# A change to a kernel

A Trainium2 kernel in raw Bass. Each change is traced through the code before it is run; then its result is given, and at the end why.

## The inputs

The reference program's inputs, by name, type and shape:

~~~text
x: float32 [2, 512, 128]
ctx_1024: float32 [2, 77, 128]
L0_xattn_in_proj_w: float32 [384, 128]
L0_xattn_in_proj_b: float32 [384]
L0_xattn_out_w: float32 [128, 128]
L0_xattn_out_b: float32 [128]
L0_xattn_score_w: float32 [1, 128]
L0_xattn_score_b: float32 [1]
L1_xattn_WQ1: float32 [128, 128]
L1_xattn_WK1: float32 [128, 128]
L1_xattn_WV1: float32 [128, 128]
L1_xattn_WQ2: float32 [128, 128]
L1_xattn_WK2: float32 [128, 128]
L1_xattn_WV2: float32 [128, 128]
L1_xattn_W_ff1: float32 [128, 512]
L1_xattn_b_ff1: float32 [512]
L1_xattn_W_ff2: float32 [512, 128]
L1_xattn_b_ff2: float32 [128]
L1_xattn_g1: float32 [128]
L1_xattn_be1: float32 [128]
L1_xattn_g2: float32 [128]
L1_xattn_be2: float32 [128]
L1_xattn_g3: float32 [128]
L1_xattn_be3: float32 [128]
L2_xattn_ln1_g: float32 [128]
L2_xattn_ln1_b: float32 [128]
L2_xattn_sa_wq: float32 [128, 128]
L2_xattn_sa_bq: float32 [128]
L2_xattn_sa_wk: float32 [128, 128]
L2_xattn_sa_bk: float32 [128]
L2_xattn_sa_wv: float32 [128, 128]
L2_xattn_sa_bv: float32 [128]
L2_xattn_sa_wo: float32 [128, 128]
L2_xattn_sa_bo: float32 [128]
L2_xattn_ln2_g: float32 [128]
L2_xattn_ln2_b: float32 [128]
L2_xattn_ca_wq: float32 [128, 128]
L2_xattn_ca_bq: float32 [128]
L2_xattn_ca_wk: float32 [128, 128]
L2_xattn_ca_bk: float32 [128]
L2_xattn_ca_wv: float32 [128, 128]
L2_xattn_ca_bv: float32 [128]
L2_xattn_ca_wo: float32 [128, 128]
L2_xattn_ca_bo: float32 [128]
L2_xattn_ln3_g: float32 [128]
L2_xattn_ln3_b: float32 [128]
L2_xattn_fc1_w: float32 [128, 512]
L2_xattn_fc1_b: float32 [512]
L2_xattn_fc2_w: float32 [512, 128]
L2_xattn_fc2_b: float32 [128]
L3_xattn_ln1_g: float32 [128]
L3_xattn_ln1_b: float32 [128]
L3_xattn_ln2_g: float32 [128]
L3_xattn_ln2_b: float32 [128]
L3_xattn_ln3_g: float32 [128]
L3_xattn_ln3_b: float32 [128]
L3_xattn_a1_wq: float32 [128, 128]
L3_xattn_a1_wk: float32 [128, 128]
L3_xattn_a1_wv: float32 [128, 128]
L3_xattn_a1_wo: float32 [128, 128]
L3_xattn_a1_bo: float32 [128]
L3_xattn_a2_wq: float32 [128, 128]
L3_xattn_a2_wk: float32 [128, 128]
L3_xattn_a2_wv: float32 [128, 128]
L3_xattn_a2_wo: float32 [128, 128]
L3_xattn_a2_bo: float32 [128]
L3_xattn_ff_w1: float32 [128, 1024]
L3_xattn_ff_b1: float32 [1024]
L3_xattn_ff_w2: float32 [512, 128]
L3_xattn_ff_b2: float32 [128]
L3_xattn_d_q1: float32 [1]
L3_xattn_d_k1: float32 [1]
L3_xattn_d_v1: float32 [1]
L3_xattn_d_w1: float32 [1]
L3_xattn_d_q2: float32 [1]
L3_xattn_d_k2: float32 [1]
L3_xattn_d_v2: float32 [1]
L3_xattn_d_w2: float32 [1]
~~~

## The kernel

This version passes the check below. Parts that the changes do not touch are left out, as marked.

~~~python
from contextlib import ExitStack
import numpy as np
import concourse.bass as bass
from concourse import mybir
F32 = mybir.dt.float32
BF16 = mybir.dt.bfloat16
F16 = mybir.dt.float16
I16 = mybir.dt.int16
ALU = mybir.AluOpType
ACT = mybir.ActivationFunctionType
AX = mybir.AxisListType.X
P = 128
D = 128
B, N, M = 2, 512, 77
H = 16
DH = D // H
QB = N // P
T = B * QB
NT = B * N
U = B * H
TOPK = 10
FF = 512
FC = FF // P
# ... lines 24 to 30 left out
ONE_SCALE = float(np.float32(1.0) / np.sqrt(np.float32(D)))
# ... lines 32 to 43 left out
SPREAD = ["L1_xattn_g1", "L1_xattn_be1", "L1_xattn_g2", "L1_xattn_be2", "L1_xattn_g3", "L1_xattn_be3",
          "L2_xattn_sa_bv", "L1_xattn_b_ff2", "L2_xattn_sa_bo", "L2_xattn_ca_bo", "L2_xattn_fc2_b",
          "L3_xattn_a1_bo", "L3_xattn_a2_bo", "L3_xattn_ff_b2"]
BIAS = {"L1.ff": "L1_xattn_b_ff2", "L2.ca0": "L2_xattn_sa_bo", "L2.co": "L2_xattn_ca_bo", "L2.ff": "L2_xattn_fc2_b",
# ... lines 48 to 50 left out
DQ1, DK1, DV1, DW1, DQ2, DK2, DV2, DW2, SCORE_B = range(9)
SQUARE = ["L1_xattn_WK2", "L1_xattn_WV2", "L2_xattn_ca_wk", "L2_xattn_ca_wv", "L3_xattn_a2_wk", "L3_xattn_a2_wv",
# ... lines 53 to 55 left out
          "L3_xattn_a1_wq", "L3_xattn_a1_wk", "L3_xattn_a1_wv", "L3_xattn_a1_wo",
          "L3_xattn_a2_wq", "L3_xattn_a2_wo"]
SQUARE_LOAD = 6
BANDS = 4
V = H // BANDS
BAND = P // BANDS
VW = DH + 1
def spare_row(v):
    return BAND - 1 - DH * v
# ... lines 65 to 70 stand in the diff
FLAT_BLOCKS = -(-FLAT // P)
FLAT_ROUND_BEHIND, FLAT_KEYS_BEHIND, FLAT_VALUES_BEHIND = 2, 3, 4
STOP = 3
def flat_pieces():
    for h in range(H):
        m = 0
        while m < M:
            block, p = divmod(h * M + m, P)
            n = min(M - m, P - p)
            yield h, m, n, block, p
            m += n
# ... lines 82 to 86 left out
def build(nc, ins, out, stop=99):
    ctx = ExitStack()
    with ctx:
        def sb(name, shape, dt=F32):
            return ctx.enter_context(nc.sbuf_tensor(name, shape, dt))
        sems = {}
        families = {
            "one": (["L1.sa", "L1.ca"], dict(s=T, exp=T, t=T, pt=T, o=T, m=T, x=T)),
            "heads": (["L2.sa", "L2.ca"], dict(sc=4 * T, max=4 * T, maxT=B * V, qs=B * V, s=8 * T, e=8 * T,
                                               pv=4 * T, o=B * V, ot=B * V, out=B * V)),
# ... lines 97 to 111 left out
        def S(name):
            name = shared.get(name, (name, 0))[0]
            if name not in sems:
                sems[name] = ctx.enter_context(nc.semaphore(name.replace(".", "_")))
            return sems[name]
# ... lines 117 to 128 left out
        W = {n: wsq[:, i, :] for i, n in enumerate(SQUARE)}
# ... lines 130 to 133 left out
        ident, ident16 = sb("ident", [P, P]), sb("ident16", [P, P], BF16)
# ... lines 135 to 144 left out
        no_weight = sb("no_weight", [P, BAND], BF16)
        e_buf = sb("e_buf", [P, 2, 2048])
        t_buf = sb("t_buf", [P, 2, 2048], BF16)
        pt_buf = sb("pt_buf", [P, 2, 512])
# ... lines 149 to 155 stand in the diff
        gel = sb("gel", [P, 2, N])
        st = sb("st", [P, T, 6])
        mv = sb("mv", [P, T, 2])
        rstd = sb("rstd", [P, T])
# ... lines 160 to 167 left out
        q_stack = sb("q_stack", [P, U * N], BF16)
        k_stack = sb("k_stack", [P, U * N], BF16)
        sders = sb("sders", [P, 16])
# ... lines 171 to 185 left out
        l0_pt = e_buf[0:M, 1, 1024:1024 + B * H * TOPK]
        l0_od = e_buf[:, 1, 1536:1536 + B * H * TOPK].rearrange("p (b h q) -> p b h q", b=B, h=H)
        l0_ot = sb("l0_ot", [P, B, TOPK])
        l0_ao = sb("l0_ao", [TOPK, B, D])
        q_int, k_int = q_stack[:, 0:NT], q_stack[:, NT:2 * NT]
        k_band = q_stack[:, 2 * NT:6 * NT].rearrange("p (v n) -> p v n", v=V)
        v_band = q_stack[:, 6 * NT:10 * NT].rearrange("p (t b h c) -> p t b h c", b=B, h=H, c=BAND)
# ... lines 193 to 201 stand in the diff
        q_shift = k_stack[:, 0:8 * NT].bitcast(F32).rearrange("p (b v n) -> p b v n", b=B, v=V)
        neg_max = k_stack[:, 8 * NT:16 * NT].bitcast(F32)
        v_one = sb("v_one", [P, QB, B, H, VW])
        e_ring = [e_buf[:, i // 2, i % 2 * NT:(i % 2 + 1) * NT].rearrange("p (j n) -> p j n", j=2) for i in range(4)]
        e_ring += [t_buf[:, i, :].bitcast(F32).rearrange("p (j n) -> p j n", j=2) for i in range(2)]
        o_sb = v_rows[:, :, :].rearrange("p (k t) d -> p k (t d)", k=2)
        ps = ctx.enter_context(nc.psum_tensor("ps", [P, 8, 512], F32))
        ps_flat = ps[:, :, :].rearrange("p b c -> p (b c)")
        def tile(a, i):
            return a[:, i * P:(i + 1) * P]
        def col(name, k=0):
            return cols[:, COL[name] + k:COL[name] + k + 1]
# ... lines 214 to 217 left out
        def half(a, i):
            return a[:, i * N:(i + 1) * N]
# ... lines 220 to 231 left out
        def ln_turn(name, k):
            if name in ("L1.ln3", "L2.ln1"):
                return B * ln_index["L1.ln3"] + 2 * k + (1 if name == "L1.ln3" else 2)
            return B * ln_index[name] + k + 1
# ... lines 236 to 245 stand in the diff
            return pair, g // V, g % V, qb
        final, final_each = {0: ("L0.x", QB), 1: ("L1.ln3.x", 1), 2: ("L2.ff.x", 1)}.get(stop, ("L3.ff.x", 1))
        block = ctx.enter_context(nc.Block())
        @block.sync
        def _(sp):
# ... lines 251 to 271 left out
            sp.wait_ge(S("L3.vflat.base"), 1)
            sp.wait_ge(S("ctx.quant"), 2)
            for h, m, n, block, p in flat_pieces():
                sp.dma_start(v_flat[p:p + n, :, block, h * DH:(h + 1) * DH], vc3[m:m + n, :, h * DH:(h + 1) * DH]
                             ).then_inc(S("L3.vflat"), 16)
            if stop >= 3:
                for n in range(PAIRS):
                    done, value = turned(n)
                    sp.wait_ge(S("ints.rounded"), 2 * (n + 1))
                    if n >= TURNING:
                        sp.wait_ge(S("ints.pt"), n - TURNING + 1)
# ... lines 283 to 296 left out
        def _(pool):
# ... lines 298 to 341 left out
            def rstds_of(name, k):
                r = rstd[:, k * QB:(k + 1) * QB]
                pool.wait_ge(S("ln.mv"), ln_turn(name, k))
                pool.tensor_scalar(r, mv[:, k * QB:(k + 1) * QB, 1], EPS, None, ALU.add).then_inc(S("ln.ve"), 1)
                pool.wait_ge(S("ln.ve"), ln_turn(name, k))
                pool.tensor_tensor(r, r, minus_half[:, :], ALU.pow).then_inc(S("ln.rstd"), 1)
# ... lines 348 to 352 left out
            def add_bias(name, free, k, halves):
                pool.wait_ge(S(free), count(*free.rsplit(".", 1)) + halves)
                bias = spread[:, SPREAD.index(BIAS[name]), :].unsqueeze(1).broadcast_to([P, QB, D])
                pool.tensor_tensor(half_rows(x, k), half_rows(x, k), bias, ALU.add).then_inc(S("add.biased"), 1)
# ... lines 357 to 372 left out
            if stop >= 1:
# ... lines 374 to 378 left out
                for h in range(B):
                    pool.wait_ge(S("L1.ln2.x"), count("L1.ln2", "x") + h + 1)
                    bias = spread[:, SPREAD.index(BIAS["L1.ff"]), :].unsqueeze(1).broadcast_to([P, QB, D])
# ... lines 382 to 410 left out
            def shift_pairs():
                def shift(n):
                    c = 2 * (n % 8)
                    pool.wait_ge(S("ints.nm"), n + 1)
                    pool.tensor_scalar(stats[:, 1, c:c + 2], stats[:, 0, c:c + 2], sders[:, 8:9], None, ALU.mult
                                       ).then_inc(S("ints.m"), 1)
                def rounded(n):
                    pool.wait_ge(S("ints.recip"), n // 2 + 1)
                    if n >= TURNING:
                        pool.wait_ge(*turned(n - TURNING))
                    for j in range(2):
                        c = 2 * (n % 8) + j
                        pool.tensor_scalar(t_rows[n % TURNING][:, j, :], e_ring[n % len(e_ring)][:, j, :],
                                          stats[:, 2, c:c + 1], 0.0, ALU.mult, ALU.add).then_inc(S("ints.rounded"), 1)
                for n in range(PAIRS + ROUND_BEHIND):
                    if n < PAIRS:
# ... lines 427 to 434 stand in the diff
                                       ).then_inc(S("cross.scaled"), 1)
            for layer in ("L2", "L3"):
                for k in range(3):
                    if stop >= int(layer[1]):
                        name, added = f"{layer}.ln{k + 1}", f"{layer}.{('ca0', 'co', 'ff')[k]}"
                        if name == "L3.ln1":
# ... lines 441 to 447 stand in the diff
                                add_bias(added, f"{name}.xh", h, B)
                        if layer == "L2" and k == 0:
                            diagonals()
                        if layer == "L2" and k == 1 and stop >= 3:
                            pool.wait_ge(S("heads.pv"), count("L2.sa", "pv") + 4 * T)
                            pool.memset(v_band[:, :, :, :, :], 0.0).then_inc(S("L3.v.base"), 1)
                    if layer == "L3" and k == 0 and stop >= 3:
                        shift_pairs()
                    if layer == "L3" and k == 1 and stop >= 3:
# ... lines 457 to 466 stand in the diff
                    turn_half(src, ready, k, each)
            def project(name, w, k, bank):
                return pe.matmul(ps[:, bank, :], w, half(xT, k), start=True, stop=True)
            def qkv(name, wq, wk, wv, k):
                pe.wait_ge(S("state.T"), state(name, k))
                project(name, wq, k, 2 + k).then_inc(S(f"{name}.q.mm"), 1)
                project(name, wk, k, 4 + k).then_inc(S(f"{name}.k.mm"), 1)
# ... lines 474 to 477 left out
            def single_attention(name, q_ready, q_count, keys, width, values, causal, between={}):
                def scores(i):
                    if i >= 2:
                        pe.wait_ge(S("one.exp"), count(name, "exp") + i - 1)
                    n = width(i)
                    mm = pe.matmul(ps[:, 2 + i % 2, 0:n], tile(qT, i), keys(i), start=True, stop=not causal)
                    if causal:
                        mm = pe.matmul(ps[:, 2 + i % 2, n - P:n], ident16[:, :], hide_q[:, :], start=False, stop=True)
                    mm.then_inc(S("one.s"), 1)
                def turn(i):
                    pe.wait_ge(S("one.exp"), count(name, "exp") + i + 1)
# ... lines 489 to 495 left out
                def outputs(i):
                    pe.wait_ge(S("one.pt"), count(name, "pt") + i + 1)
                    if i >= 2:
                        pe.wait_ge(S("one.x"), count(name, "x") + i - 1)
                    n = width(i)
                    for c in range(0, n, P):
                        w = min(P, n - c)
                        mm = pe.matmul(ps[:, 6 + i % 2, 0:P], pt_buf[0:w, i % 2, c:c + P], values(i, c // P),
                                       start=(c == 0), stop=(c + P >= n))
                    mm.then_inc(S("one.o"), 1)
# ... lines 506 to 515 left out
            def out_rows(name, w2, k):
                pe.wait_ge(S("ff.hid"), count(name, "hid") + FC * (k + 1))
# ... lines 518 to 522 left out
            def feed_forward(name, w1, w2):
                pe.wait_ge(S("ffw.loaded"), 96)
                for n in range(B * FC):
                    k, c = divmod(n, FC)
                    if c == 0:
                        pe.wait_ge(S("state.T"), state(name, k))
                    if n >= 4:
                        pe.wait_ge(S("ff.hid"), count(name, "hid") + n - 3)
                    pe.matmul(ps[:, HIDDEN[n % 4], :], tile(w1, c), half(xT, k), start=True, stop=True
                              ).then_inc(S("ff.h"), 1)
                    if c == 0 and k >= 1:
                        out_rows(name, w2, k - 1)
                out_rows(name, w2, B - 1)
            def gated_feed_forward(name, w1, w2):
# ... lines 537 to 542 stand in the diff
                        pe.wait_ge(S("ff.hid"), count(name, "hid") + n - 1)
                    pe.matmul(ps[:, HIDDEN[2 * (n % 2)], :], tile(w1, c), half(xT, k), start=True, stop=True)
                    pe.matmul(ps[:, HIDDEN[2 * (n % 2) + 1], :], tile(w1, FC + c), half(xT, k), start=True, stop=True
                              ).then_inc(S("ff.h"), 1)
                for k in range(B):
                    out_rows(name, w2, k)
# ... lines 549 to 561 stand in the diff
                for j in range(BANDS):
                    r = slice(BAND * j, BAND * (j + 1))
                    mm = pe.matmul(ps[:, 4 * (i % 2) + j, 0:n], qT[r, at:at + P], keys(r), start=True, stop=not causal)
                if causal:
# ... lines 566 to 577 left out
            def head_outputs(name, blocks, rows, keys, values, ready, each):
                def scores(m):
                    g, kb = divmod(m, blocks)
                    b, v = divmod(g, V)
                    for pair in range(2):
                        n = 2 * m + pair
                        slot = n % 3
                        pe.wait_ge(S("heads.qs"), count(name, "qs") + max(g + 1, 2 * slot + 2))
                        if n >= 3:
                            pe.wait_ge(S("heads.e"), count(name, "e") + n - 2)
                        for j in (2 * pair, 2 * pair + 1):
                            r = slice(BAND * j, BAND * (j + 1))
                            mm = pe.matmul(ps[0:rows, 2 * slot + j % 2, 0:N - kb * P], keys(b, v, r, kb),
                                           q_shift[r, b, v, kb * P:N], start=True, stop=True)
                        mm.then_inc(S("heads.s"), 1)
                def outputs(m):
                    g, kb = divmod(m, blocks)
                    b, v = divmod(g, V)
                    pe.wait_ge(S(ready), count(*ready.rsplit(".", 1)) + each * (m + 1))
                    if m == 0:
                        pe.wait_ge(S("heads.qs"), count(name, "qs") + B * V)
                    if kb == 0 and g >= 1:
                        pe.wait_ge(S("heads.o"), count(name, "o") + g)
                    for j in range(BANDS):
                        e = e_ring[(2 * m + j // 2) % len(e_ring)]
                        mm = pe.matmul(ps[BAND * j:BAND * j + VW, 6, kb * P:N], values(b, v, j, kb),
                                       e[0:rows, j % 2, 0:N - kb * P], start=(kb == 0), stop=(kb == blocks - 1))
                    mm.then_inc(S("heads.pv"), 1)
# ... lines 606 to 622 left out
            def cross():
                def scores(i):
                    if i >= 2:
                        pe.wait_ge(S("cross.sub"), i - 1)
                    for g, (h0, n) in enumerate(CROSS_GROUPS):
                        mm = pe.matmul(ps[:, 3 * (i % 2) + g, 0:n * M], tile(q_int, i), km3[:, i // QB, h0:h0 + n, :],
                                       start=True, stop=True)
                    mm.then_inc(S("cross.s"), 1)
                def outputs(i):
                    b, t = divmod(i, QB)
                    pe.wait_ge(S("cross.keys"), i + 1)
                    for c in range(FLAT_BLOCKS):
                        mm = pe.matmul(ps[:, 6 + b, t * P:(t + 1) * P], v_flat[:, b, c, :],
# ... lines 636 to 648 stand in the diff
                for t in range(QB):
                    mm = pe.transpose(ps[:, k, t * P:(t + 1) * P], x[:, k * QB + t, :], ident[:, :])
                mm.then_inc(S("L0.turned"), 1)
            pe.wait_ge(S("cols.loaded"), 16)
            pe.transpose(ps[:, 2, 0:NCOL], col_rows[:, :], ident[0:NCOL, 0:NCOL]).then_inc(S("cols.turned"), 1)
# ... lines 654 to 665 left out
            pe.wait_ge(S("L0.xT"), B)
            for b in range(B):
                mm = pe.matmul(ps[0:2, 4, :], z3[:, 1 - b:3 - b], half(xT, b), start=(b == 0), stop=(b == 1))
            mm.then_inc(S("L0.scores"), 1)
# ... lines 670 to 676 left out
            for layer, (wk, wv, bv) in enumerate(ctx_w):
                bank = (5, 6, 7, 0)[layer]
# ... lines 679 to 760 left out
            if stop >= 2:
# ... lines 762 to 792 left out
                pe.wait_ge(S("L2.ca.q"), B)
# ... lines 794 to 801 left out
            if stop >= 3:
# ... lines 803 to 805 left out
                pe.wait_ge(S("L3.ints"), 3 * B)
                def int_scores(n):
                    pair, b, v, qb = pair_of(n)
                    if n >= 3:
                        pe.wait_ge(S("ints.exp"), 2 * (n - 2))
# ... lines 811 to 814 left out
                    mm.then_inc(S("ints.s"), 1)
                def int_outputs(n):
                    pair, b, v, qb = pair_of(n)
                    pe.wait_ge(S("ints.pt"), n + 1)
                    if n == PAIRS // B:
                        pe.wait_ge(S("state.T"), state("L3.ca0", 0))
                    if n % (PAIRS // B) == 0:
                        for band in range(BANDS):
                            pe.matmul(ps[BAND * band:BAND * (band + 1), 7, :], no_weight[:, :], half(k_int, b),
                                      start=True, stop=False)
                    for kb in range(QB):
                        for j in range(2):
                            band = 2 * pair + j
                            c = (j * QB + kb) * P
                            mm = pe.matmul(ps[BAND * band:BAND * (band + 1), 7, qb * P:(qb + 1) * P],
                                           v_band[:, kb, b, V * band + v, :], t_keys[n % len(t_keys)][:, c:c + P],
# ... lines 831 to 861 stand in the diff
                    act.wait_ge(S(mm), k + 1)
                    if bias is None:
                        copy(half(dst, k), ps[:, bank + k, :], sem)
                    else:
                        act.activation(half(dst, k), ps[:, bank + k, :], ACT.Identity, bias=bias).then_inc(S(sem), 1)
            def single_attention(name, width):
                for i in range(T + 1):
                    if i < T:
# ... lines 870 to 872 left out
                        act.activation(e_buf[:, i % 2, 0:width(i)], ps[:, 2 + i % 2, 0:width(i)], ACT.Exp,
                                       bias=stats[:, 1, i:i + 1], scale=ONE_SCALE, accum_out=stats[:, 2, i:i + 1]
                                       ).then_inc(S("one.exp"), 1)
# ... lines 876 to 882 left out
            def hidden(name, func, bias):
                for n in range(B * FC):
                    k, c = divmod(n, FC)
                    act.wait_ge(S("ff.h"), count(name, "h") + n + 1)
                    act.activation(half(hid[:, c, :], k), ps[:, HIDDEN[n % 4], :], func, bias=col(bias, c)
                                   ).then_inc(S("ff.hid"), 1)
            def head_exps(name, blocks, rows):
                for n in range(2 * B * V * blocks):
                    kb = n // 2 % blocks
                    act.wait_ge(S("heads.s"), count(name, "s") + n + 1)
                    if n >= len(e_ring):
                        act.wait_ge(S("heads.pv"), count(name, "pv") + (n - len(e_ring)) // 2 + 1)
# ... lines 895 to 897 left out
            def cross():
                def rounded(i):
                    act.wait_ge(S("cross.scaled"), i + 1)
                    if i >= len(flat_rows):
                        act.wait_ge(*turned(PAIRS + i - len(flat_rows)))
# ... lines 903 to 918 stand in the diff
            act.wait_ge(S("wT.turned"), 1)
            copy(wT[:, :, :].rearrange("p t d -> p (t d)"), ps[:, 3, :], "wT.made")
            act.wait_ge(S("cols.made"), 1)
            for layer, bias in enumerate((col("L0_xattn_in_proj_b", 1), None, col("L2_xattn_ca_bk"), None)):
                act.wait_ge(S("ctx.mm"), layer + 1)
                src = ps[:, (5, 6, 7, 0)[layer], 0:B * M]
                if bias is None:
                    copy(kc[:, layer, :], src, "ctx.k")
                else:
                    act.activation(kc[:, layer, :], src, ACT.Identity, bias=bias).then_inc(S("ctx.k"), 1)
            act.wait_ge(S("L0.picked"), 1)
            copy(l0_xs[:, :], ps[:, 3, 0:B * TOPK], "L0.picked.sb")
            act.wait_ge(S("L0.sub"), 1)
            act.activation(l0_p, l0_p, ACT.Exp, scale=HEAD_SCALE).then_inc(S("L0.exp"), 1)
# ... lines 933 to 945 left out
            if stop >= 2:
                for k in range(B):
                    state_out("L2.sa", col("L2_xattn_ln1_g"), col("L2_xattn_ln1_b"), [k])
                    act.wait_ge(S("L2.sa.q.mm"), k + 1)
                    act.activation(half(qT, k), ps[:, 2 + k, :], ACT.Identity, scale=HEAD_SCALE, bias=bq_scaled[:, :]
                                   ).then_inc(S("L2.sa.qk"), 1)
# ... lines 952 to 956 left out
                for v in range(V):
                    act.activation(k1[:, v, :], kT[:, :], ACT.Identity, scale=band_mask[:, v:v + 1],
                                   bias=band_one[:, v:v + 1]).then_inc(S("L2.sa.ones"), 1)
                head_exps("L2.sa", QB, P)
                state_out("L2.ca0")
                state_out("L2.ca", col("L2_xattn_ln2_g"), col("L2_xattn_ln2_b"))
                project_out(qT, "L2.ca.q.mm", 2, "L2.ca.qraw", col("L2_xattn_ca_bq"))
                head_exps("L2.ca", 1, M)
                state_out("L2.co")
                state_out("L2.ff", col("L2_xattn_ln3_g"), col("L2_xattn_ln3_b"))
# ... lines 967 to 975 stand in the diff
                        act.wait_ge(S("ints.rounded"), 2 * (n - len(e_ring) + 1))
                    for j in range(2):
                        c = 2 * (n % 8) + j
                        act.activation(e_ring[n % len(e_ring)][:, j, :], ps[:, 2 * (n % 3) + j, :], ACT.Exp,
                                       bias=stats[:, 1, c:c + 1], scale=sders[:, 8:9],
# ... lines 981 to 988 stand in the diff
                    c = n % FC
                    act.wait_ge(S("L3.ff.h"), count("L3.ff", "h") + n + 1)
                    if n >= 2:
                        act.wait_ge(S("L3.ff.hid"), count("L3.ff", "hid") + n - 1)
                    act.activation(gel[:, n % 2, :], ps[:, HIDDEN[2 * (n % 2) + 1], :], ACT.Gelu,
                                   bias=col("L3_xattn_ff_b1", FC + c)).then_inc(S("L3.ff.gel"), 1)
        @block.vector
        def _(dve):
# ... lines 997 to 1001 left out
            def moments(name, k, ready, each):
                dve.wait_ge(S(ready), count(*ready.rsplit(".", 1)) + each * (k + 1))
                for t in range(k * QB, (k + 1) * QB):
                    ins = dve.bn_stats(st[:, t, :], x[:, t, :])
                then(ins)
                for t in range(k * QB, (k + 1) * QB):
                    ins = dve.bn_aggr(mv[:, t, :], st[:, t, :])
                ins.then_inc(S("ln.mv"), 1)
            def normal(name, k, to=None):
                dve.wait_ge(S("ln.rstd"), ln_turn(name, k))
                for t in range(k * QB, (k + 1) * QB):
                    ins = dve.tensor_scalar(xh[:, t, :], x[:, t, :], mv[:, t, 0:1], rstd[:, t:t + 1],
                                            ALU.subtract, ALU.mult)
                ins.then_inc(S(f"{name}.xh"), 1)
                if to is not None:
                    dve.wait_ge(S(f"{name}.xh"), count(name, "xh") + k + 1)
                    dve.tensor_tensor(half_rows(x, k), half_rows(xh, k),
                                      spread[:, to, :].unsqueeze(1).broadcast_to([P, QB, D]), ALU.mult
                                      ).then_inc(S(f"{name}.scaled"), 1)
            def norm(name, ready, each, to=None):
                for k in range(B):
# ... lines 1023 to 1028 stand in the diff
                    dve.wait_ge(S(f"{name}.biased"), count(name, "biased") + k + 1)
                    dve.tensor_tensor(half_rows(x, k), bank_rows(bank + k), half_rows(x, k), ALU.add
                                      ).then_inc(S(f"{name}.x"), 1)
            def single_attention(name, width):
                for i in range(T + 2):
# ... lines 1034 to 1041 left out
                    if i >= 2:
# ... lines 1043 to 1045 left out
                        dve.wait_ge(S("one.exp"), count(name, "exp") + j + 1)
# ... lines 1047 to 1050 left out
            def rotate(dst, raw, swapped, scale, sem, turn):
# ... lines 1052 to 1054 left out
                dve.tensor_tensor(half(dst[0], dst[1]), a, b, ALU.add).then_inc(S(sem), 1)
# ... lines 1056 to 1058 left out
            def quantise(dst, src, tmp, recip_step):
                in_steps(src, tmp, recip_step)
                return dve.tensor_scalar(dst, tmp, MAGIC, None, ALU.subtract)
# ... lines 1062 to 1067 left out
            def head_outputs(name, blocks):
                for g in range(B * V):
                    b, v = divmod(g, V)
                    dve.wait_ge(S("heads.pv"), count(name, "pv") + blocks * (g + 1))
# ... lines 1072 to 1081 left out
            def cross():
                def by_head(a):
                    return a.rearrange("p (h m) -> p h m", m=M)
                def shifted(i):
                    m = cr_max[:, i % 4, :]
                    banks = [by_head(ps[:, 3 * (i % 2) + g, 0:n * M]) for g, (_, n) in enumerate(CROSS_GROUPS)]
                    dve.wait_ge(S("cross.s"), i + 1)
                    for s, (h0, n) in zip(banks, CROSS_GROUPS):
                        ins = dve.tensor_reduce(m[:, h0:h0 + n], s, AX, ALU.max)
                    then(ins)
                    if i >= len(flat_e):
                        dve.wait_ge(S("cross.rounded"), i - len(flat_e) + 1)
                    for s, (h0, n) in zip(banks, CROSS_GROUPS):
                        ins = dve.tensor_tensor(by_head(flat_e[i % len(flat_e)][:, h0 * M:(h0 + n) * M]), s,
                                                m[:, h0:h0 + n].unsqueeze(2).broadcast_to([P, n, M]), ALU.subtract)
                    ins.then_inc(S("cross.sub"), 1)
                def recips(i):
                    dve.wait_ge(S("cross.exp"), i + 1)
                    then(dve.tensor_reduce(cr_sum[:, i % 4, :], by_head(flat_e[i % len(flat_e)]), AX, ALU.add))
                    then(dve.tensor_scalar(cr_sum[:, i % 4, :], cr_sum[:, i % 4, :], sc(DW2), None, ALU.mult))
                    dve.reciprocal(cr_rec[:, i % 4, :], cr_sum[:, i % 4, :]).then_inc(S("cross.recip"), 1)
                def keys(i):
                    dve.wait_ge(*turned(PAIRS + i))
                    if i >= len(flat_keys):
# ... lines 1106 to 1118 stand in the diff
            for v in range(V):
                ins = dve.tensor_reduce(band_one[:, v:v + 1],
                                        ident[:, :].rearrange("p (j c) -> p j c", c=BAND)[:, :, spare_row(v)],
                                        AX, ALU.add)
# ... lines 1123 to 1130 left out
            dve.tensor_copy(z3[:, 1:2], col("L0_xattn_score_w")).then_inc(S("L0.z3"), 1)
# ... lines 1132 to 1138 left out
            dve.wait_ge(S("L0.scores"), 1)
# ... lines 1140 to 1149 left out
            for layer in range(4):
                dve.wait_ge(S("ctx.k"), layer + 1)
                src = ps[0:M, (5, 6, 7, 0)[layer], 160:160 + B * D]
# ... lines 1153 to 1286 left out
            if stop >= 3:
                for k in range(B):
                    dve.wait_ge(S("L3.sa.q.mm"), k + 1)
                    quantise(half(q_int, k), ps[:, 2 + k, :], half(ta, k), sders[:, DQ1:DQ1 + 1]
                             ).then_inc(S("L3.ints"), 1)
                    dve.wait_ge(S("L3.sa.k.mm"), k + 1)
                    quantise(half(k_int, k), ps[:, 4 + k, :], half(tb, k), sders[:, DK1:DK1 + 1]
                             ).then_inc(S("L3.ints"), 1)
# ... lines 1295 to 1302 left out
                    ins.then_inc(S("L3.ints"), 1)
                dve.wait_ge(S("L3.ints"), 3 * B)
# ... lines 1305 to 1308 left out
                def maxima(n):
                    c = 2 * (n % 8)
                    dve.wait_ge(S("ints.s"), n + 1)
                    dve.tensor_reduce(stats[:, 0, c:c + 2], ps[:, 2 * (n % 3):2 * (n % 3) + 2, :], AX, ALU.max,
                                      negate=True).then_inc(S("ints.nm"), 1)
                def recips(m):
                    s, r = (stats[:, k, 4 * (m % 4):4 * (m % 4) + 4] for k in (3, 2))
                    dve.wait_ge(S("ints.exp"), 4 * (m + 1))
                    then(dve.tensor_scalar(s, s, sc(DW1), None, ALU.mult))
                    dve.reciprocal(r, s).then_inc(S("ints.recip"), 1)
                def keys(n):
                    dve.wait_ge(*turned(n))
                    if n >= len(t_keys):
# ... lines 1322 to 1327 stand in the diff
                    m = n - ROUND_BEHIND
                    if 0 <= m < PAIRS and m % 2 == 0:
# ... lines 1330 to 1346 stand in the diff
                add_to_x("L3.ff", 4)
def kernel(**inputs):
    import concourse.bacc as bacc
    from concourse.bass_utils import run_bass_kernel_spmd as run
# ... lines 1351 to 1371 left out
~~~

## The check

Each version is built for the chip and then run in the instruction-level simulator with its race detector on. The run must end, and the outputs must be finite and agree with the reference within bounds. A version can fail by a data race, a semaphore race, a deadlock, NaN or inf, wrong values, a read of memory that it has not written, or a refusal by the build. The simulator fills memory that was never written with NaN and refuses most reads of bytes that still belong to an earlier tile. The race detector takes semaphore waits and drains, with what follows from them, as order. Queue order serves between TensorE's matmuls and transposes, except in the row-tile case below; on another engine it does not order a compute instruction's write after an earlier compute instruction's read, whatever the distance. It also counts as data races, when nothing orders them, two engines on one PSUM bank and 32-partition quadrant, reads included; two matmuls from different row tiles of one tiling mode into one bank and quadrant; and two Pool instructions in which different Q7 cores both read or both write the same 16 partitions, the cores being counted from each operand's start partition. A wait on an engine's compute instruction covers its earlier compute instructions. Most reads of SBUF or PSUM bytes last written under another tensor's name are refused, padding included.

## Change 1, to the kernel above

~~~diff
--- before.py
+++ after.py
@@ -65,6 +65,8 @@
 ROUND_BEHIND, KEYS_BEHIND, VALUES_BEHIND = 3, 6, 7
 TURNING = 4
 PAIRS = 2 * B * V * QB
+PROJECTED_AT, ADDED_AT, NORMAL_AT, TURNED_AT, QUERIES_AT, QUANT_AT = 40, 40, 43, 44, 46, 48
+CROSS_AT = PAIRS + 1
 HIDDEN = (2, 3, 6, 7)
 CROSS_GROUPS = [(0, 6), (6, 6), (12, 4)]
 FLAT = H * M
@@ -149,7 +151,8 @@
         xT = sb("xT", [P, NT])
         xh = sb("xh", [P, T, D])
         ctxT = sb("ctxT", [P, B * M])
-        qT, kT = sb("qT", [P, NT]), sb("kT", [P, NT])
+        qk = sb("qk", [P, 2 * NT])
+        qT, kT = qk[:, 0:NT], qk[:, NT:2 * NT]
         ta, tb = sb("ta", [P, NT]), sb("tb", [P, NT])
         v_rows = sb("v_rows", [P, T, D])
         hid = e_buf[:, :, :].rearrange("p a (c n) -> p (a c) n", n=NT)
@@ -193,9 +196,11 @@
         t_rows = [k_stack[:, i * NT:(i + 1) * NT].bitcast(I16).rearrange("p (j n) -> p j n", j=2) for i in range(TURNING)]
         t_turned = [k_stack[:, i * NT:(i + 1) * NT].bitcast(I16) for i in range(TURNING, 2 * TURNING)]
         t_keys = [k_stack[:, i * NT:(i + 1) * NT] for i in range(2 * TURNING, 2 * TURNING + 3)]
-        flat_e = [e_buf[:, :, :].rearrange("p a n -> p (a n)")[:, i * FLAT:(i + 1) * FLAT] for i in range(3)]
+        flat_e = [qk[:, 0:FLAT]]
+        flat_e += [e_buf[:, :, :].rearrange("p a n -> p (a n)")[:, i * FLAT:(i + 1) * FLAT] for i in range(2)]
         flat_rows, flat_turned, flat_keys = (
-            [k_stack[:, i * FLAT_BLOCKS * P:(i + 1) * FLAT_BLOCKS * P] for i in range(k, k + 3)] for k in (0, 3, 6))
+            [a[:, i * FLAT_BLOCKS * P:(i + 1) * FLAT_BLOCKS * P] for i in range(3)]
+            for a in (q_stack[:, 10 * NT:], k_stack[:, (2 * TURNING + 3) * NT:], k_stack))
         flat_rows, flat_turned = ([a.bitcast(I16) for a in t] for t in (flat_rows, flat_turned))
         km = q_stack[:, 0:8 * NT].bitcast(F32).rearrange("p (v n) -> p v n", v=V)
         k1 = q_stack[:, 8 * NT:16 * NT].bitcast(F32).rearrange("p (v n) -> p v n", v=V)
@@ -236,10 +241,12 @@
         turns = ["L1.sa", "L1.ca", "L1.ff", "L2.sa", "L2.ca0", "L2.ca", "L2.co", "L2.ff",
                  "L3.sa", "L3.ca0", "L3.ca", "L3.co", "L3.ff"]
         def state(name, k):
+            if name in ("L3.ca0", "L3.ca"):
+                return B * turns.index("L3.ca0") + 2 * k + (1 if name == "L3.ca0" else 2)
             return B * turns.index(name) + k + 1
         def turnings(name, k):
             by_dims = ("L1.sa", "L3.ca0", "L3.co")
-            return state(name, k) - B * sum(turns.index(name) > turns.index(other) for other in by_dims)
+            return B * turns.index(name) + k + 1 - B * sum(turns.index(name) > turns.index(other) for other in by_dims)
         def pair_of(n):
             m, pair = divmod(n, 2)
             g, qb = divmod(m, QB)
@@ -427,8 +434,15 @@
                         shift(n)
                     if n >= ROUND_BEHIND:
                         rounded(n - ROUND_BEHIND)
+                    if n == ADDED_AT + 1:
+                        rstds_of("L3.ln2", 0)
             def flat_scaled():
                 for i in range(T):
+                    if i == 1:
+                        rstds_of("L3.ln2", 1)
+                    if i == 3:
+                        for h in range(B):
+                            add_bias("L3.co", "L3.ln2.xh", h, B)
                     e = flat_e[i % len(flat_e)].rearrange("p (h m) -> p h m", m=M)
                     pool.wait_ge(S("cross.recip"), i + 1)
                     pool.tensor_tensor(e, e, cr_rec[:, i % 4, :].unsqueeze(2).broadcast_to([P, H, M]), ALU.mult
@@ -441,7 +455,7 @@
                             for h in range(B):
                                 rstds_of(name, h)
                                 add_bias(added, f"{name}.xh", h, h + 1)
-                        elif name != "L2.ln1":
+                        elif name not in ("L2.ln1", "L3.ln2"):
                             for h in range(B):
                                 rstds_of(name, h)
                             for h in range(B):
@@ -457,10 +471,11 @@
                         flat_scaled()
         @block.tensor
         def _(pe):
-            def turn_half(src, ready, k, each=1):
+            def turn_half(src, ready, k, each=1, bank=None):
+                bank = k if bank is None else bank
                 pe.wait_ge(S(ready), count(*ready.rsplit(".", 1)) + each * (k + 1))
                 for t in range(QB):
-                    mm = pe.transpose(ps[:, k, t * P:(t + 1) * P], src[:, k * QB + t, :], ident[:, :])
+                    mm = pe.transpose(ps[:, bank, t * P:(t + 1) * P], src[:, k * QB + t, :], ident[:, :])
                 mm.then_inc(S("state.turned"), 1)
             def turn_state(src, ready, each=1):
                 for k in range(B):
@@ -537,6 +552,8 @@
                 pe.wait_ge(S("ffw.loaded"), 96)
                 for n in range(B * FC):
                     k, c = divmod(n, FC)
+                    if n == FC - 1:
+                        turn_half(xh, "L3.ln3.xh", 1)
                     if c == 0:
                         pe.wait_ge(S("state.T"), state(name, k))
                     if n >= 2:
@@ -549,13 +566,15 @@
             def out_project(name, wo, rows_ready, each=1):
                 turn_state(xh, rows_ready, each)
                 project_rows(name, wo)
+            def project_half(name, wo, k, bank):
+                pe.wait_ge(S("state.T"), state(name, k))
+                for t in range(QB):
+                    o = ps[:, bank, t * P:(t + 1) * P]
+                    mm = pe.matmul(o, tile(xT, k * QB + t), wo, start=True, stop=True)
+                mm.then_inc(S(f"{name}.o"), 1)
             def project_rows(name, wo):
                 for k in range(B):
-                    pe.wait_ge(S("state.T"), state(name, k))
-                    for t in range(QB):
-                        o = ps[:, 2 + k, t * P:(t + 1) * P]
-                        mm = pe.matmul(o, tile(xT, k * QB + t), wo, start=True, stop=True)
-                    mm.then_inc(S(f"{name}.o"), 1)
+                    project_half(name, wo, k, 2 + k)
             def head_maxima(name, i, at, n, keys, causal):
                 if i >= 2:
                     pe.wait_ge(S("heads.max"), count(name, "max") + i - 1)
@@ -636,13 +655,29 @@
                                        tile(flat_keys[i % len(flat_keys)], c), start=(c == 0),
                                        stop=(c == FLAT_BLOCKS - 1))
                     mm.then_inc(S("cross.pv"), 1)
-                pe.wait_ge(S("cross.q"), B)
-                pe.wait_ge(S("L3.vflat"), 16 * len(list(flat_pieces())))
-                for i in range(T + FLAT_VALUES_BEHIND):
-                    if i < T:
+                def first():
+                    pe.wait_ge(S("cross.q"), 1)
+                    pe.wait_ge(S("ints.exp"), 2 * PAIRS)
+                    for i in range(2):
                         scores(i)
-                    if i >= FLAT_VALUES_BEHIND:
-                        outputs(i - FLAT_VALUES_BEHIND)
+                def rest():
+                    pe.wait_ge(S("L3.vflat"), 16 * len(list(flat_pieces())))
+                    for i in range(2, T + FLAT_VALUES_BEHIND):
+                        if i == QB:
+                            turn_half(xh, "L3.ln2.xh", 1, bank=7)
+                            queries(1, 7)
+                            pe.wait_ge(S("cross.q"), B)
+                        if i < T:
+                            scores(i)
+                        if i >= FLAT_VALUES_BEHIND:
+                            outputs(i - FLAT_VALUES_BEHIND)
+                        if i == T + 1:
+                            pe.wait_ge(S("cross.sub"), T)
+                            project_half("L3.co", W["L3_xattn_a2_wo"], 0, 4)
+                return first, rest
+            def queries(k, bank):
+                pe.wait_ge(S("state.T"), state("L3.ca", k))
+                project("L3.ca", W["L3_xattn_a2_wq"], k, bank).then_inc(S("L3.ca.q.mm"), 1)
             pe.wait_ge(S("const.made"), 7)
             pe.wait_ge(S("x.loaded"), 16)
             for k in range(B):
@@ -831,31 +866,37 @@
                                            start=False, stop=(v == V - 1 and qb == QB - 1 and kb == QB - 1))
                     mm.then_inc(S("ints.pv"), 1)
                 pe.wait_ge(S("L3.kmask"), B * V)
+                first, rest = cross()
                 for n in range(PAIRS + VALUES_BEHIND):
                     if n < PAIRS:
                         int_scores(n)
                     if n >= VALUES_BEHIND:
                         int_outputs(n - VALUES_BEHIND)
-                project_rows("L3.ca0", W["L3_xattn_a1_wo"])
-                turn_state(xh, "L3.ln2.xh")
-                for k in range(B):
-                    pe.wait_ge(S("state.T"), state("L3.ca", k))
-                    project("L3.ca", W["L3_xattn_a2_wq"], k, 2 + k).then_inc(S("L3.ca.q.mm"), 1)
-                cross()
-                project_rows("L3.co", W["L3_xattn_a2_wo"])
-                turn_state(xh, "L3.ln3.xh")
+                    if n == PROJECTED_AT:
+                        project_half("L3.ca0", W["L3_xattn_a1_wo"], 0, 6)
+                    if n == TURNED_AT:
+                        turn_half(xh, "L3.ln2.xh", 0, bank=6)
+                    if n == QUERIES_AT:
+                        queries(0, 6)
+                    if n == CROSS_AT:
+                        first()
+                project_half("L3.ca0", W["L3_xattn_a1_wo"], 1, 7)
+                rest()
+                turn_half(xh, "L3.ln3.xh", 0)
+                project_half("L3.co", W["L3_xattn_a2_wo"], 1, 5)
                 gated_feed_forward("L3.ff", l3_w1, l3_w2)
         @block.scalar
         def _(act):
             def copy(o, i, sem):
                 act.activation(o, i, ACT.Copy).then_inc(S(sem), 1)
-            def state_out(name, g=None, b=None, halves=range(B)):
+            def state_out(name, g=None, b=None, halves=range(B), bank=None):
                 for k in halves:
                     act.wait_ge(S("state.turned"), turnings(name, k))
+                    turned_at = k if bank is None else bank
                     if g is None:
-                        copy(half(xT, k), ps[:, k, :], "state.T")
+                        copy(half(xT, k), ps[:, turned_at, :], "state.T")
                     else:
-                        act.activation(half(xT, k), ps[:, k, :], ACT.Identity, scale=g, bias=b
+                        act.activation(half(xT, k), ps[:, turned_at, :], ACT.Identity, scale=g, bias=b
                                        ).then_inc(S("state.T"), 1)
             def project_out(dst, mm, bank, sem, bias=None, halves=range(B)):
                 for k in halves:
@@ -903,16 +944,25 @@
                     act.activation(flat_rows[i % len(flat_rows)][:, 0:FLAT], flat_e[i % len(flat_e)], ACT.Identity
                                    ).then_inc(S("cross.rounded"), 1)
                 for i in range(T + FLAT_ROUND_BEHIND):
+                    if i == 2:
+                        outputs_out(1)
+                    if i == 3:
+                        state_out("L3.ca", col("L3_xattn_ln2_g"), col("L3_xattn_ln2_b"), [1], 7)
                     if i < T:
                         act.wait_ge(S("cross.sub"), i + 1)
                         e = flat_e[i % len(flat_e)]
                         act.activation(e, e, ACT.Exp, scale=sders[:, 9:10]).then_inc(S("cross.exp"), 1)
                     if i >= FLAT_ROUND_BEHIND:
                         rounded(i - FLAT_ROUND_BEHIND)
-                for b in range(B):
-                    act.wait_ge(S("cross.pv"), QB * (b + 1))
-                    act.activation(half(xT, b), ps[:, 6 + b, :], ACT.Identity, scale=sders[:, 11:12]
-                                   ).then_inc(S("state.T"), 1)
+                    if i == T:
+                        cross_out(0)
+                cross_out(1)
+            def cross_out(b):
+                act.wait_ge(S("cross.pv"), QB * (b + 1))
+                act.activation(half(xT, b), ps[:, 6 + b, :], ACT.Identity, scale=sders[:, 11:12]).then_inc(S("state.T"), 1)
+            def outputs_out(b):
+                act.wait_ge(S("ints.pv"), PAIRS // B * (b + 1))
+                act.activation(half(xT, b), ps[:, 7, :], ACT.Identity, scale=sders[:, 10:11]).then_inc(S("state.T"), 1)
             for k in range(B):
                 act.wait_ge(S("L0.turned"), k + 1)
                 copy(half(xT, k), ps[:, k, :], "L0.xT")
@@ -967,9 +1017,6 @@
                 hidden("L2.ff", ACT.Gelu_apprx_tanh, "L2_xattn_fc1_b")
             if stop >= 3:
                 state_out("L3.sa", col("L3_xattn_ln1_g"), col("L3_xattn_ln1_b"))
-                def outputs_out(b):
-                    act.wait_ge(S("ints.pv"), PAIRS // B * (b + 1))
-                    act.activation(half(xT, b), ps[:, 7, :], ACT.Identity, scale=sders[:, 10:11]).then_inc(S("state.T"), 1)
                 for n in range(PAIRS):
                     act.wait_ge(S("ints.m"), n + 1)
                     if n >= len(e_ring):
@@ -981,8 +1028,8 @@
                                        accum_out=stats[:, 3, c:c + 1]).then_inc(S("ints.exp"), 1)
                     if n == PAIRS // B + VALUES_BEHIND - 2:
                         outputs_out(0)
-                outputs_out(1)
-                state_out("L3.ca", col("L3_xattn_ln2_g"), col("L3_xattn_ln2_b"))
+                    if n == TURNED_AT:
+                        state_out("L3.ca", col("L3_xattn_ln2_g"), col("L3_xattn_ln2_b"), [0], 6)
                 cross()
                 state_out("L3.ff", col("L3_xattn_ln3_g"), col("L3_xattn_ln3_b"))
                 for n in range(B * FC):
@@ -1023,6 +1070,9 @@
                     moments(name, k, ready, each)
                 for k in range(B):
                     normal(name, k, to)
+            def cross_queries(k, bank):
+                dve.wait_ge(S("L3.ca.q.mm"), k + 1)
+                quantise(half(q_int, k), ps[:, bank, :], half(ta, k), sders[:, DQ2:DQ2 + 1]).then_inc(S("L3.ca.q"), 1)
             def add_to_x(name, bank, halves=range(B)):
                 for k in halves:
                     dve.wait_ge(S(f"{name}.o"), count(name, "o") + k + 1)
@@ -1106,13 +1156,27 @@
                         dve.wait_ge(S("cross.pv"), i - len(flat_keys) + 1)
                     dve.tensor_scalar(flat_keys[i % len(flat_keys)], flat_turned[i % len(flat_turned)], QMAX, None,
                                       ALU.min).then_inc(S("cross.keys"), 1)
-                for i in range(T + FLAT_KEYS_BEHIND):
-                    if i < T:
-                        shifted(i)
-                    if 1 <= i <= T:
-                        recips(i - 1)
-                    if i >= FLAT_KEYS_BEHIND:
-                        keys(i - FLAT_KEYS_BEHIND)
+                def rest():
+                    for i in range(2, T + FLAT_KEYS_BEHIND):
+                        if i == 2:
+                            add_to_x("L3.ca0", 6, [1])
+                            moments("L3.ln2", 1, "L3.ca0.x", 1)
+                        if i == QB:
+                            cross_queries(1, 7)
+                        if i < T:
+                            shifted(i)
+                        if i <= T:
+                            recips(i - 1)
+                        if i >= FLAT_KEYS_BEHIND:
+                            keys(i - FLAT_KEYS_BEHIND)
+                        if i == 2:
+                            normal("L3.ln2", 1)
+                        if i == T:
+                            add_to_x("L3.co", 4, [0])
+                            moments("L3.ln3", 0, "L3.co.x", 1)
+                        if i == T + 1:
+                            normal("L3.ln3", 0)
+                return shifted, recips, rest
             dve.wait_ge(S("const.made"), 7)
             dve.tensor_reduce(band_mask[:, :], head_mask[:, :].rearrange("p (j v) -> p v j", v=V), AX, ALU.add
                               ).then_inc(S("bands.made"), 1)
@@ -1322,6 +1386,7 @@
                         dve.wait_ge(S("ints.pv"), n - len(t_keys) + 1)
                     dve.tensor_scalar(t_keys[n % len(t_keys)], t_turned[n % TURNING], QMAX, None, ALU.min
                                       ).then_inc(S("ints.pt"), 1)
+                shifted, cross_recips, rest = cross()
                 for n in range(PAIRS + KEYS_BEHIND):
                     if n < PAIRS:
                         maxima(n)
@@ -1330,17 +1395,26 @@
                         recips(m // 2)
                     if n >= KEYS_BEHIND:
                         keys(n - KEYS_BEHIND)
-                add_to_x("L3.ca0", 2)
-                norm("L3.ln2", "L3.ca0.x", 1)
-                for k in range(B):
-                    dve.wait_ge(S("L3.ca.q.mm"), k + 1)
-                    quantise(half(q_int, k), ps[:, 2 + k, :], half(ta, k), sders[:, DQ2:DQ2 + 1]
-                             ).then_inc(S("L3.ca.q"), 1)
-                cross()
-                add_to_x("L3.co", 2)
-                norm("L3.ln3", "L3.co.x", 1)
+                    if n == ADDED_AT:
+                        add_to_x("L3.ca0", 6, [0])
+                        moments("L3.ln2", 0, "L3.ca0.x", 1)
+                    if n == NORMAL_AT:
+                        normal("L3.ln2", 0)
+                    if n == QUANT_AT:
+                        cross_queries(0, 6)
+                    if n == CROSS_AT:
+                        shifted(0)
+                    if n == CROSS_AT + 2:
+                        shifted(1)
+                    if n == CROSS_AT + 3:
+                        cross_recips(0)
+                rest()
+                add_to_x("L3.co", 4, [1])
+                moments("L3.ln3", 1, "L3.co.x", 1)
                 for n in range(B * FC):
                     k, c = divmod(n, FC)
+                    if n == 1:
+                        normal("L3.ln3", 1)
                     dve.wait_ge(S("L3.ff.gel"), n + 1)
                     dve.scalar_tensor_tensor(half(hid[:, c, :], k), ps[:, HIDDEN[2 * (n % 2)], :], col("L3_xattn_ff_b1", c),
                                              gel[:, n % 2, :], ALU.add, ALU.mult).then_inc(S("L3.ff.hid"), 1)
~~~

### Trace

1. Hunks in diff order.
 - Constants: 40, 40, 43, 44, 46, 48 and `CROSS_AT = 65` (`PAIRS` = 64).
 - `qT`, `kT` become views of `qk`.
 - `flat_e[0]` moves to `qk`, `flat_e[1..2]` to `e_buf`; `flat_rows` to `q_stack` from 10·NT, `flat_turned` to `k_stack` from 11·NT, `flat_keys` to `k_stack` from 0.
 - `state` interleaves L3.ca0 and L3.ca; `turnings` keeps its old formula.
 - Pool: `rstds_of("L3.ln2", ·)` and `add_bias("L3.co")` move into `shift_pairs` and `flat_scaled`.
 - PE: `turn_half` takes a bank; the gated feed-forward turns half 1 at `n == FC - 1`; `project_half`, `queries`, and `first`/`rest` of cross; banks 4 to 7.
 - ACT: `state_out` takes a bank; `outputs_out`, `cross_out` moved.
 - DVE: `cross_queries`, a split cross, and `normal("L3.ln3", 1)` inside the feed-forward loop at `n == 1`.

2. `state.T` numbers. `turns.index("L3.ca0")` is 9, so ca0/0, ca/0, ca0/1, ca/1 are 19, 20, 21, 22; L3.co 23, 24; L3.ff 25, 26. ACT issues `outputs_out(0)` at n = 37, `state_out` L3.ca [0] at n = 44, `outputs_out(1)` at cross i = 2, L3.ca [1] at i = 3, then `cross_out(0)`, `cross_out(1)`. The order agrees.

3. `state.turned` numbers. L3.sa ends at 16+2−2 = 16. L3.ca is 20+k+1−4 = 17, 18. L3.ff is 24+k+1−6 = 19, 20. PE turns ln2/0, ln2/1, ln3/0, ln3/1 in that order. The numbers agree.

4. Do the insertions in the pair loop block each other? PE at n = 40 has `int_scores(40)` (exps through 37) and `int_outputs(33)` (`keys(33)`, DVE n = 39), then needs `state.T` 19, which ACT gives at n = 37 after `int_outputs(31)`. DVE at n = 40 waits for that projection with `maxima(40)` already issued. Pool's `rstds_of` at n = 41 follows DVE's moments, and DVE's `normal` at 43 follows Pool. PE at 44 turns into bank 6, ACT at 44 evacuates it, PE at 46 projects, DVE at 48 quantises. Each needs only work that does not wait for it. No cycle here.

5. Bank 6 and q_int half 0. Scores use 2·(n%3)+j, banks 0 to 5, and outputs use bank 7. Bank 6 passes from PE to DVE (`L3.ca0.o`), to PE (`L3.ln2.xh`), to ACT (`state.turned`), to PE (`state.T` 20), to DVE (`L3.ca.q.mm`), to PE (`cross.q` 1). `q_int` half 0 serves b = n//32 = 0, last used at n = 31. Since `L3.ca.q.mm` comes from a later PE instruction, the overwrite is ordered.

6. Is `e_buf` overwritten too early by `shifted(1)`? `flat_e[1]` is columns 0 to 1231, under `e_ring[0]` and `e_ring[1]`, last read by `rounded(60)` and `rounded(61)`. At DVE n = 67, `keys(61)` comes first and waits `turned(61)`; its DMA waits `ints.rounded` for 2·62. `flat_e[2]`, columns 1232 to 2463, also touches `e_ring[2]`, last read by `rounded(62)`; it is written after `keys(63)`. Closed. `flat_e[0]`, 1232 of the 2048 columns of `qk`, has no L3 reader in the printed lines.

7. The flat buffers. Each holds 10·128 = 1280 columns, three are 3840: `flat_rows` ends at 14080 and `flat_turned` at 15104, both below 16384. `flat_keys` (0 to 3839) lies over `t_rows`, whose DMAs DVE has awaited through `turned(60..63)`. The 48 padding columns of `flat_rows` now hold bytes of `k1`, also part of `q_stack`, and `k1` fills 8·NT to 16·NT. They are read as int16, so they stay finite. Whether the padding rows of `v_flat` are zero depends on `L3.vflat.base`, whose memset is left out; this change does not touch it.

8. Cross, first trips. PE's `first` waits `ints.exp` 128, which frees banks 0 to 5. DVE runs `shifted(0)` at 65, `shifted(1)` at 67, `recips(0)` at 68 (ACT's exp 0 needs `cross.sub` 1). ACT at i = 2 waits `ints.pv` 64, given by `int_outputs(63)` after `keys(63)` at DVE n = 69. PE then projects into bank 7 and DVE adds it. Pool at i = 1 makes rstd, and DVE runs `normal` at the end of i = 2. ACT at i = 3 waits `state.turned` 18, given by PE at i = 4, which needs scores 2 and 3 and the xh of DVE's i = 2. It proceeds.

9. Cross, last trips. PE at i = 9 does `outputs(5)` (`keys(5)`, DVE i = 8), waits `cross.sub` 8, then projects into bank 4 on `state.T` 23 from ACT i = 8, which needs `cross.pv` 4. DVE adds at the end of i = 8 and runs `normal("L3.ln3", 0)` at i = 9 after Pool's rstd. Pool reaches that after its eighth scale, fed by `recips(7)` at DVE i = 8. `add_bias` at Pool i = 3 waits for both ln2 xh halves, so x is free. No cycle.

10. The tail. PE turns ln3 half 0 into bank 0 (`state.turned` 19), projects half 1 into bank 5, then enters `gated_feed_forward`. DVE adds half 1, takes moments, and enters its loop with n = 0: `dve.wait_ge(S("L3.ff.gel"), n + 1)`, so gel ≥ 1. `normal("L3.ln3", 1)` comes only at n = 1. Who gives gel 1? ACT's loop does, but before it stands the unchanged `state_out("L3.ff", col("L3_xattn_ln3_g"), col("L3_xattn_ln3_b"))`, with `halves=range(B)`. For k = 1 it waits `state.turned` ≥ 20.

11. Who gives 20? `turn_half(xh, "L3.ln3.xh", 1)` on PE at n = FC−1 = 3. It waits for two xh halves; the second comes from DVE after its n = 0 trip, which waits for gel 1. ACT cannot make gel 1 before 20. The cycle is ACT → PE → DVE → ACT.

12. Could another increment break it? PE at n = 0 and n = 1 issues its hidden matmuls, since `state.T` 25 arrives. At n = 2 it waits for `ff.hid` of count+1, which DVE makes at its n = 0, also behind gel 1. That is a second cycle, met before the turn is issued. Counts 17, 18 and 19 are all spent, so 20 has no other source. Pool has made the rstd of half 1 but cannot replace the turn; its `add_bias` for L3.ff waits for both xh halves and stops too.

13. Weighing. The buffer overlays and the bank 6 and 7 handoffs close by waits. The tail does not: ACT handles both L3.ff halves before any gel, while PE and DVE now defer half 1 until after the first gel. This does not depend on the schedule. The forecast is a deadlock at the start of the L3 feed-forward, with no earlier fault in the printed lines.

Verdict before the run: it deadlocks (chance of passing: 3 in 100).

### Result

The version deadlocked.

~~~text
DeadlockException: Deadlock detected!
simulate(): machine quiescent with 47 timeline(s) still parked — deadlock:
  core 0 I-1028: parked on SemWait { wait: SyncWait { sync_type: semaphore, id: 143, ant_name: Some("norm_xh"), wait_mode: sem_ge_imm, wait_value: Some(12), wait_reg: None }, receive_overhead_ns: 35 }
  core 0 I-309: parked on SemWait { wait: SyncWait { sync_type: semaphore, id: 122, ant_name: Some("add_x"), wait_mode: sem_ge_imm, wait_value: Some(13), wait_reg: None }, receive_overhead_ns: 0 }
  core 0 I-3526: parked on SemWait { wait: SyncWait { sync_type: semaphore, id: 202, ant_name: Some("ff_hid"), wait_mode: sem_ge_imm, wait_value: Some(17), wait_reg: None }, receive_overhead_ns: 29 }
[cut]
~~~

## Trying a fix

Steps 10 to 12 found this: `ff_hid` 17 fits PE's `ff.hid` wait at n = 2, `norm_xh` 12 likely Pool's `add_bias` for L3.ff, `add_x` 13 likely the output; the rest is cut. A repair can let ACT make the first gels before half 1's `state_out`.

~~~diff
--- before.py
+++ after.py
@@ -1032,7 +1032,9 @@
                         state_out("L3.ca", col("L3_xattn_ln2_g"), col("L3_xattn_ln2_b"), [0], 6)
                 cross()
-                state_out("L3.ff", col("L3_xattn_ln3_g"), col("L3_xattn_ln3_b"))
+                state_out("L3.ff", col("L3_xattn_ln3_g"), col("L3_xattn_ln3_b"), [0])
                 for n in range(B * FC):
                     c = n % FC
+                    if n == FC - 1:
+                        state_out("L3.ff", col("L3_xattn_ln3_g"), col("L3_xattn_ln3_b"), [1])
                     act.wait_ge(S("L3.ff.h"), count("L3.ff", "h") + n + 1)
                     if n >= 2:
~~~

ACT now makes gels 1 to 3 from half 0 alone. DVE's n = 0 and n = 1 trips follow, PE turns half 1 at n = 3, and ACT at n = 3 gives `state.T` 26 before PE's n = 4 needs it. The wait for `state.turned` 20 also covers PE's last earlier read of half 1 of `xT`. Counts keep their order. The remaining risk is a race or wrong value that the deadlock hid, above all in left-out lines; it weighs less than the closed cycle. Chance of passing: 87 in 100.

The patched version passed the check.

The run confirms that the cycle is broken and that no later fault shows in the simulator; the patched version was not run on a chip. The patch cures the fault: both halves still pass through `state_out`, and the deferred turn and `normal` stay in the loops. Giving `[1]` at `n == FC` would also do by the code, since PE first needs `state.T` 26 at n = 4. The sources of `norm_xh` and `add_x` remain guesses.

## Why change 1 failed

The rule, which the code's own waits set, is that each engine runs its stream in order, so a wait must not stand ahead of work that its own release needs. Before the change, `norm("L3.ln3", ...)` on DVE and `turn_state(xh, "L3.ln3.xh")` on PE finished both halves ahead of the feed-forward loops, so ACT could safely take both before its first gel.

A chip would hang as well: these are semaphore waits that nothing can satisfy, which the Trainium skill's hang guide ("Debugging Trainium Hangs") lists as a cause of hangs. The deadlocking version was not run on a chip.

The trace in hindsight. Steps 10 to 12 decided it, and they hold; step 12 also placed the stops of PE and Pool. The patched version keeps every buffer overlay and bank handoff of steps 5 to 9, so its pass supports, in the simulator, the orders that those steps found. Step 7 left the `v_flat` padding to an unprinted memset; the pass shows no fault there.

To carry over. When a change defers one half of a stage on some engines into a later loop, check every other engine's handler for that half: a handler still looping over both halves ahead of that loop can wait for work that its own later instructions must release.
